# A change to a kernel

A Trainium2 kernel in raw Bass. Each change is traced through the code before it is run; then its result is given, and at the end why.

## The inputs

From the reference program:

~~~python
kernel_name = 'mk_seq_postln_d1_jaxref_r4_d61c99'
~~~

The reference program's inputs, by name, type and shape:

~~~text
L0_attn_x: float32 [8, 1024, 512]
L0_attn_wq: float32 [512, 512]
L0_attn_wk: float32 [512, 512]
L0_attn_wv: float32 [512, 512]
L0_attn_wout: float32 [512, 512]
L0_attn_lambda_q1: float32 [64]
L0_attn_lambda_q2: float32 [64]
L0_attn_lambda_k1: float32 [64]
L0_attn_lambda_k2: float32 [64]
L0_attn_subln_weight: float32 [128]
L0_ffn_gate_w: float32 [64, 512]
L0_ffn_w1: float32 [64, 352, 512]
L0_ffn_w2: float32 [64, 512, 352]
L0_ffn_w3: float32 [64, 352, 512]
L0_ffn_sw1: float32 [704, 512]
L0_ffn_sw2: float32 [512, 704]
L0_ffn_sw3: float32 [704, 512]
~~~

## The kernel

This version passes the check below. Parts that the changes do not touch are left out, as marked.

~~~python
from contextlib import ExitStack
import numpy as np
import concourse.bass as bass
from concourse import mybir
F32 = mybir.dt.float32
F32R = mybir.dt.float32r
BF16 = mybir.dt.bfloat16
I32 = mybir.dt.int32
U32 = mybir.dt.uint32
ALU = mybir.AluOpType
ACT = mybir.ActivationFunctionType
AX = mybir.AxisListType
P = 128
BATCH, SEQ, DIM = 8, 1024, 512
TOKENS = BATCH * SEQ
KD = DIM // P
HALF = 64
SUBS = DIM // HALF
HEADS = SUBS // 2
VD = 2 * HALF
FREQ = HALF // 2
GROUP = P // FREQ
LAMBDA_INIT = 0.8 - 0.6 * float(np.exp(-0.3 * 12))
SCALE = 1.0 / (128**-0.5)
EPS = 1e-5
EXPERTS, TOPK, CAP, INTER = 64, 6, 128, 352
SHARED = 704
CHUNK = 512
DMA = 16
class Stage:
    def __init__(self, nc, name):
        self.nc, self.name, self.stack = nc, name, ExitStack()
    def __enter__(self):
        return self
    def __exit__(self, *error):
        return self.stack.__exit__(*error)
    def sbuf(self, name, shape, dt=F32):
        return self.stack.enter_context(self.nc.sbuf_tensor(f"{self.name}_{name}", shape, dt))
    def psum(self, name, shape, dt=F32):
        return self.stack.enter_context(self.nc.psum_tensor(f"{self.name}_{name}", shape, dt))
    def sem(self, name):
        return self.stack.enter_context(self.nc.semaphore(f"{self.name}_{name}"))
def split_product(nc, out, lhs, rhs, first, last):
    nc.tensor.matmul(out, lhs[0], rhs[0], start=first, stop=False)
    nc.tensor.matmul(out, lhs[0], rhs[1], start=False, stop=False)
    return nc.tensor.matmul(out, lhs[1], rhs[0], start=False, stop=last)
def project(nc, x_t, w_qk, w_v, rope_plain, rope_cross, q_parts, k_parts, v_parts):
    x_view = x_t.rearrange("(k p) t -> p k t", p=P)
    with Stage(nc, "proj") as st:
# ... lines 50 to 83 left out
        PAIRS = 2 * SUBS // GROUP
        VT = CHUNK // P
        chunks = 2 * BATCH
        with nc.Block() as block:
# ... lines 88 to 152 left out
            def _(dve):
# ... lines 154 to 161 left out
                def qk_low(c, m):
                    dve.wait_ge(hi_done, PAIRS * c + m + 1)
                    nc.vector.tensor_tensor(out_lo[m % 2][:], turned[m % 2][:], out_hi[m % 2][:].bitcast(F32), ALU.subtract).then_inc(lo_done, 1)
                def v_low(c, m):
                    dve.wait_ge(v_hi_done, VT * c + m + 1)
                    nc.vector.tensor_tensor(v_out[m % 2][:, :, 1, :], ps_v[m % 2][:], v_out[m % 2][:, :, 0, :].bitcast(F32), ALU.subtract).then_inc(v_lo_done, 1)
                with dve.Fori(0, BATCH) as b:
                    for half in range(2):
# ... lines 170 to 172 left out
                        for m in range(PAIRS):
# ... lines 174 to 177 left out
                            for src, table, dst, sem in ((0, plain, by_real, real_done), (1, cross, by_imag, imag_done)):
                                nc.vector.tensor_tensor(
                                    dst[i][:],
                                    ps_qk[i][:, src : src + 1, :].to_broadcast([P, 2, CHUNK]),
                                    table[m // 2][:, :, cols],
                                    ALU.mult,
                                ).then_inc(sem if src == 0 else qk_read, 1)
                            dve.wait_ge(real_done, n + 1)
                            dve.wait_ge(qk_read, n + 3)
                            nc.vector.tensor_tensor(turned[i][:], by_real[i][:], by_imag[i][:], ALU.add).then_inc(turned_done, 1)
                            if m:
                                qk_low(c, m - 1)
# ... lines 190 to 220 left out
                                    (x_hi[half][:, k, toks], x_lo[half][:, k, toks]),
                                    (wv[0][:, k, :], wv[1][:, k, :]),
                                    k == 0, k == KD - 1)
                            last.then_inc(v_done, 1)
def attend(nc, q_parts, k_parts, v_parts, x, lambdas, subln, w_out, gate_t, ident_in, before_in, empty_slots, x1, x1_parts, total, slots):
    TILES = SEQ // P
    QT = 4
    QUADS = 2 * HEADS
    STEPS = QUADS * QT
    DIFF, TURN, LOW, VALUE, BACK, SQUARE, OUT, GATE, ROUTE, PLACE, SLOT = 1, 2, 3, 6, 9, 10, 24, 28, 30, 32, 34
    VALUE_TILES = [(0, 1, 2, 3), (4, 5, 6), (7,)]
    HALF_TILES = TILES // 2
    LOADS_QK = 8
    BIG = 1.0e6
    with Stage(nc, "att") as st:
        q_buf = [st.sbuf(f"q{i}", [P, 2, CHUNK], F32R) for i in range(2)]
        k_buf = [st.sbuf(f"k{i}", [P, 2, SEQ], F32R) for i in range(2)]
        v_buf = [st.sbuf(f"v{i}", [P, TILES, 2 * VD], F32R) for i in range(2)]
        prob = [[st.sbuf(f"prob{s}{i}", [P, SEQ]) for i in range(2)] for s in range(2)]
# ... lines 240 to 268 left out
        before = st.sbuf("before", [P, P], BF16)
        ones = st.sbuf("ones", [P, P], BF16)
        zeros = st.sbuf("zeros", [P, DIM])
        iota_i = st.sbuf("iota_i", [P, EXPERTS], I32)
        iota = st.sbuf("iota", [P, EXPERTS])
        token_i = st.sbuf("token_i", [P, 1], I32)
        token = st.sbuf("token", [P, 1])
# ... lines 276 to 280 left out
        x_in = [st.sbuf(f"x_in{i}", [P, DIM]) for i in range(2)]
        summed = st.sbuf("summed", [P, DIM])
        stats = st.sbuf("stats", [P, 6])
        mean_var = st.sbuf("mean_var", [P, 2])
        var_eps = st.sbuf("var_eps", [P, 1])
        neg_mean = st.sbuf("neg_mean", [P, 1])
# ... lines 287 to 294 left out
        top_val = st.sbuf("top_val", [P, 8])
        top_idx = st.sbuf("top_idx", [P, 8], U32)
        chosen = [st.sbuf(f"chosen{i}", [P, TOPK]) for i in range(2)]
        hit = st.sbuf("hit", [P, TOPK, EXPERTS])
# ... lines 299 to 303 left out
        hit_pos = st.sbuf("hit_pos", [P, TOPK, EXPERTS])
        pos_k = st.sbuf("pos_k", [P, TOPK])
# ... lines 306 to 315 left out
        POS = slice(P, P + EXPERTS)
        weights_in, lam_loaded, consts_in, pads_out = (st.sem(n) for n in ("weights_in", "lam_loaded", "consts_in", "pads_out"))
        held = st.sem("held")
# ... lines 319 to 332 left out
        y_done, sum_done, stats_done, mv_done = (st.sem(n) for n in ("y_done", "sum_done", "stats_done", "mv_done"))
        ln_step, ln_done, x1_done = st.sem("ln_step"), st.sem("ln_done"), st.sem("x1_done")
# ... lines 335 to 338 left out
        route_step, chosen_done, hit_step, mask_done = (st.sem(n) for n in ("route_step", "chosen_done", "hit_step", "mask_done"))
        pos_done, pos_read, seen_done, hit_pos_done, pos_k_done = (st.sem(n) for n in ("pos_done", "pos_read", "seen_done", "hit_pos_done", "pos_k_done"))
        slot_step, slot_done, token_done, entry_free = (st.sem(n) for n in ("slot_step", "slot_done", "token_done", "entry_free"))
        scattered = [st.sem(f"scattered{i}") for i in range(QT)]
        SETUP_POOL, SETUP_DVE = 6, 8
        ROUTE_STEPS, HIT_STEPS, SLOT_STEPS, RMS_STEPS, LN_STEPS = 4, 3, 4, 4, 3
        SCATTER = DMA * TOPK
        TILES_ALL = TOKENS // P
        def turns(mode):
            return range(SLOT - QT + 1 if mode == "last" else STEPS)
        def live(mode, jl, lag):
            return jl >= lag if mode == "first" else jl < lag if mode == "last" else True
        def quad(b, jl, lag):
            return QUADS * b + (jl - lag) // QT, (jl - lag) // QT % QUADS
        def tile(b, jl, lag):
            at = (jl - lag) // QT
            return TILES * b + at, at % TILES, TILES // 2 * b + at // 2
        def wait_past(eng, sem, value):
            if not isinstance(value, int) or value > 0:
                eng.wait_ge(sem, value)
        def load_qk(sp, b, q):
            th, h, i = q // HEADS, q % HEADS, q % 2
            own = slice(th * CHUNK, th * CHUNK + CHUNK)
            for s in range(2):
                src = slice((2 * h + s) * FREQ, (2 * h + s + 1) * FREQ)
                for ri in range(2):
                    at = s * HALF + ri * FREQ
                    sp.dma_start(q_buf[i][at : at + FREQ].bitcast(F32), q_parts[b, :, ri, src, own].rearrange("l f t -> f l t")).then_inc(qk_in[i], DMA)
                    sp.dma_start(k_buf[i][at : at + FREQ].bitcast(F32), k_parts[b, :, ri, src, :].rearrange("l f t -> f l t")).then_inc(qk_in[i], DMA)
        def load_v(sp, b, q):
            sp.dma_start(v_buf[q % 2][:].bitcast(F32), v_parts[b, q % HEADS].rearrange("(t p) c -> p t c", p=P)).then_inc(v_in[q % 2], DMA)
        def sp_turns(sp, b, mode):
            for jl in turns(mode):
# ... lines 372 to 388 left out
                if live(mode, jl, OUT):
                    n, k, pair = tile(b, jl, OUT)
                    if t == 0:
                        wait_past(sp, sum_done, n - 1)
                        sp.sem_inc(held, 1)
                        sp.dma_start(x_in[k % 2][:], x[bass.ds(n * P, P), :]).then_inc(x_loaded[k % 2], DMA)
# ... lines 395 to 399 left out
        def pe_turns(pe, b, mode):
            for jl in turns(mode):
# ... lines 402 to 434 left out
                if i < len(VALUE_TILES) and live(mode, jl, VALUE):
                    qn, q = quad(b, jl, VALUE)
                    if i == 0:
                        pe.wait_ge(hi_done, QT * (qn + 1))
                        pe.wait_ge(lo_done, QT * (qn + 1))
                        pe.wait_ge(lo2_done, QT * (qn + 1))
                        pe.wait_ge(v_in[q % 2], DMA * (QUADS // 2 * b + (jl - VALUE) // QT // 2 + 1))
                        wait_past(pe, raw_done, qn)
                    for c in VALUE_TILES[i]:
# ... lines 444 to 465 left out
        def pe_turn_heads(pe, b, jl):
            n, _, _ = tile(b, jl, OUT)
            pe.wait_ge(normed_done, n + 1)
            wait_past(pe, score_done, n)
            for h in range(HEADS):
                last = nc.tensor.transpose(ps_m[:, h * P : h * P + P], normed[:, h, :], ident[:])
            last.then_inc(at_done, 1)
        def pe_product(pe, b, jl):
            n, _, _ = tile(b, jl, OUT)
            pe.wait_ge(weight_step, 3)
            pe.wait_ge(at_lo_done, n + 1)
            for e in range(KD):
                last = split_product(nc, ps_m[:], (heads_t[0][:, e, :], heads_t[1][:, e, :]), (wo[0][:, e, :], wo[1][:, e, :]), e == 0, e == KD - 1)
            last.then_inc(y_done, 1)
        def pe_turn_x1(pe, b, jl):
            n, k, _ = tile(b, jl, OUT)
            pe.wait_ge(sum_done, n + 1)
            pe.wait_ge(x1_done, n + 1)
            for c in range(KD):
                last = nc.tensor.transpose(ps_m[:, c * P : c * P + P], x1_buf[k % 2][:, c * P : c * P + P], ident[:])
            last.then_inc(xt_done, 1)
# ... lines 487 to 502 left out
        def act_turns(act, b, mode):
            for jl in turns(mode):
# ... lines 505 to 511 left out
                if live(mode, jl, LOW):
                    _, q = quad(b, jl, LOW)
                    t = (jl - LOW) % QT
                    act.wait_ge(rest_done, STEPS * b + jl - LOW + 1)
                    nc.scalar.copy(diff_lo[q % 2][:, HALF_TILES:, t * P : t * P + P], ps_t[:, HALF_TILES:, :]).then_inc(lo2_done, 1)
                if mode == "first" and jl == QUADS:
# ... lines 518 to 520 left out
                if live(mode, jl, 0):
                    for s in range(2):
                        exp(act, b, jl, s)
                if piece == 0 and live(mode, jl, GATE):
                    act.wait_ge(lmax_done, n)
                    wait_past(act, route_step, ROUTE_STEPS * (n - 1))
                    nc.scalar.activation(score_exp[:], ps_m[:, 0:EXPERTS], ACT.Exp, bias=logit_max[:], accum_out=score_sum[:]).then_inc(score_done, 1)
                if piece == 3 and live(mode, jl, OUT):
                    act.wait_ge(xt_done, n + 1)
                    wait_past(act, gate_done, n)
                    wait_past(act, parts_stored, DMA * n)
                    nc.scalar.copy(x1_t[:, 0], ps_m[:].rearrange("p (h t) -> p h t", t=P)).then_inc(xt_hi_done, 1)
                if live(mode, jl, TURN):
                    qn, q = quad(b, jl, TURN)
                    t = (jl - TURN) % QT
                    act.wait_ge(t_done, STEPS * b + jl - TURN + 1)
                    wait_past(act, value_done, qn - 1)
                    nc.scalar.copy(diff_hi[q % 2][:, :, t * P : t * P + P], ps_t[:]).then_inc(hi_done, 1)
                if piece == BACK % QT and live(mode, jl, BACK):
                    _, q = quad(b, jl, BACK)
                    act.wait_ge(back_done, quad(b, jl, BACK)[0] + 1)
                    nc.scalar.copy(raw[:, q // HEADS, :, q % HEADS, :], ps_o[:].rearrange("p (t d) -> p t d", d=VD)).then_inc(raw_done, 1)
                if live(mode, jl, SQUARE):
                    qn, q = quad(b, jl, SQUARE)
                    h, par, t = q % HEADS, q // HEADS, (jl - SQUARE) % QT
                    act.wait_ge(raw_done, qn + 1)
                    wait_past(act, square_done, STEPS * b + jl - SQUARE)
                    nc.scalar.activation(square_junk[:], raw[:, par, t, h, :], ACT.Square, scale=VD**-0.5, accum_out=squares[:, par, t, h : h + 1]).then_inc(square_done, 1)
                if piece == 2 and live(mode, jl, OUT):
                    act.wait_ge(ln_done, n + 1)
                    wait_past(act, x1_stored[k % 2], 2 * DMA * pair)
                    wait_past(act, xt_done, n - 1)
                    nc.scalar.activation(x1_buf[k % 2][:], summed[:], ACT.Identity, bias=shift[:], scale=rstd[:]).then_inc(x1_done, 1)
                if piece == 0 and live(mode, jl, OUT):
                    act.wait_ge(at_done, n + 1)
                    wait_past(act, y_done, n)
                    nc.scalar.copy(heads_t[0][:], ps_m[:].rearrange("p (h t) -> p h t", t=P)).then_inc(at_hi_done, 1)
        def exp(act, b, jl, s):
            j, i = STEPS * b + jl, jl % 2
            act.wait_ge(max_done[s], j + 1)
            wait_past(act, diff_done, j - 1)
            if s == 0:
                q, t = jl // QT, jl % QT
                wait_past(act, normed_done, TILES * (b - 1) + QT * (q // HEADS) + t + 1)
                total = mass0[:, q // HEADS, t, q % HEADS : q % HEADS + 1]
            else:
                total = mass1[:, i : i + 1]
            nc.scalar.activation(prob[s][i][:], ps_s[s][:], ACT.Exp, bias=neg_max[:, s, i : i + 1], accum_out=total).then_inc(exp_done[s], 1)
        def dve_turns(dve, b, mode):
            for jl in turns(mode):
                piece = jl % QT
                n, k, pair = tile(b, jl, OUT)
                if live(mode, jl, LOW):
                    _, q = quad(b, jl, LOW)
                    t = (jl - LOW) % QT
                    own = (slice(None), slice(0, HALF_TILES), slice(t * P, t * P + P))
                    dve.wait_ge(hi_done, STEPS * b + jl - LOW + 1)
                    nc.vector.tensor_tensor(diff_lo[q % 2][own], ps_t[:, 0:HALF_TILES, :], diff_hi[q % 2][own].bitcast(F32), ALU.subtract).then_inc(lo_done, 1)
                if piece == 1 and live(mode, jl, OUT):
                    dve.wait_ge(at_hi_done, n + 1)
                    nc.vector.tensor_tensor(heads_t[1][:], ps_m[:].rearrange("p (h t) -> p h t", t=P), heads_t[0][:].bitcast(F32), ALU.subtract).then_inc(at_lo_done, 1)
                if live(mode, jl, DIFF):
                    i = (jl - DIFF) % 2
                    j = STEPS * b + jl - DIFF
                    q1, t1 = (jl - DIFF) // QT % QUADS, (jl - DIFF) % QT
                    dve.wait_ge(exp_done[1], j + 1)
                    nc.vector.reciprocal(mass1_inv[:, i : i + 1], mass1[:, i : i + 1]).then_inc(inv_done, 1)
                if piece == 2 and live(mode, jl, ROUTE):
                    dve_route(dve, b, jl, 0)
                if live(mode, jl, 0):
                    row_max(dve, b, jl, 0)
                if piece == 2 and live(mode, jl, ROUTE):
                    dve_route(dve, b, jl, 1)
                if live(mode, jl, 0):
                    row_max(dve, b, jl, 1)
                if piece == 0 and live(mode, jl, PLACE):
                    read_positions(dve, tile(b, jl, PLACE)[0], live(mode, jl, GATE))
                if piece == 0 and live(mode, jl, GATE):
                    dve.wait_ge(gate_done, n)
                    nc.vector.tensor_reduce(logit_max[:], ps_m[:, 0:EXPERTS], AX.X, ALU.max, negate=True).then_inc(lmax_done, 1)
                if live(mode, jl, DIFF):
                    dve.wait_ge(inv_done, j + 1)
                    nc.vector.scalar_tensor_tensor(weight2[:, i : i + 1], mass1_inv[:, i : i + 1], mass0[:, q1 // HEADS, t1, q1 % HEADS : q1 % HEADS + 1], neg_lam[:], ALU.mult, ALU.mult).then_inc(weight_done, 1)
                if piece == 2 and live(mode, jl, ROUTE):
                    dve_route(dve, b, jl, 2)
                if live(mode, jl, DIFF):
                    dve.wait_ge(weight_done, j + 1)
                    wait_past(dve, t_done, j - 1)
                    nc.vector.scalar_tensor_tensor(diff[i][:], prob[1][i][:], weight2[:, i : i + 1], prob[0][i][:], ALU.mult, ALU.add).then_inc(diff_done, 1)
                if piece == 1 and live(mode, jl, OUT):
                    dve.wait_ge(y_done, n + 1)
                    dve.wait_ge(x_loaded[k % 2], DMA * (pair + 1))
                    wait_past(dve, x1_done, n)
                    nc.vector.tensor_tensor(summed[:], ps_m[:], x_in[k % 2][:], ALU.add).then_inc(sum_done, 1)
                    dve.wait_ge(sum_done, n + 1)
                    nc.vector.bn_stats(stats[:], summed[:]).then_inc(stats_done, 1)
                    dve.wait_ge(stats_done, n + 1)
                    wait_past(dve, ln_done, n)
                    dve.sem_inc(held, 1)
                    nc.vector.bn_aggr(mean_var[:], stats[:]).then_inc(mv_done, 1)
                if piece == 2 and live(mode, jl, SLOT):
                    r = tile(b, jl, SLOT)[0]
                    dve.wait_ge(hit_pos_done, r + 1)
                    nc.vector.tensor_reduce(pos_k[:], hit_pos[:], AX.X, ALU.add).then_inc(pos_k_done, 1)
                if piece == 3 and live(mode, jl, OUT):
                    dve.wait_ge(xt_hi_done, n + 1)
                    nc.vector.tensor_tensor(x1_t[:, 1], ps_m[:].rearrange("p (h t) -> p h t", t=P), x1_t[:, 0].bitcast(F32), ALU.subtract).then_inc(xt_lo_done, 1)
        def dve_route(dve, b, jl, place):
            r, k, _ = tile(b, jl, ROUTE)
            done = ROUTE_STEPS * r
            if place == 0:
                dve.wait_ge(score_done, r + 1)
                nc.vector.reciprocal(score_inv[:], score_sum[:]).then_inc(route_step, 1)
                wait_past(dve, chosen_done, r)
                dve.sem_inc(held, 1)
                nc.vector.max(top_val[:], score_exp[:]).then_inc(route_step, 1)
            if place == 1:
                dve.wait_ge(route_step, done + 2)
                dve.sem_inc(held, 1)
                nc.vector.max_index(top_idx[:], top_val[:], score_exp[:]).then_inc(route_step, 1)
                dve.wait_ge(entry_free, r + 1)
                nc.vector.tensor_scalar(entry[k % QT][:, :, 1], top_val[:, 0:TOPK], score_inv[:], None, ALU.mult).then_inc(route_step, 1)
            if place == 2:
                dve.wait_ge(route_step, done + 3)
                wait_past(dve, hit_pos_done, r)
                nc.vector.tensor_tensor(
                    hit[:], iota[:].unsqueeze(1).to_broadcast([P, TOPK, EXPERTS]),
                    top_idx[:, 0:TOPK].unsqueeze(2).to_broadcast([P, TOPK, EXPERTS]), ALU.is_equal).then_inc(hit_step, 1)
        def read_positions(dve, n, gated):
            dve.wait_ge(pos_done, n + 1)
            if gated:
                dve.wait_ge(gate_done, n + 2)
            nc.vector.tensor_copy(pos[:], ps_m[:, POS]).then_inc(pos_read, 1)
            nc.vector.tensor_tensor(mask_seen[:], mask_seen[:], mask[:], ALU.add).then_inc(seen_done, 1)
        def row_max(dve, b, jl, s):
            i = jl % 2
            dve.wait_ge(s_done[s], STEPS * b + jl + 1)
            nc.vector.tensor_reduce(neg_max[:, s, i : i + 1], ps_s[s][:], AX.X, ALU.max, negate=True).then_inc(max_done[s], 1)
        def pool_norm(pool, n, par, t, j):
            pool.wait_ge(exp_done[0], j + 1)
            nc.gpsimd.tensor_tensor(mass_squared[:], mass0[:, par, t, :], mass0[:, par, t, :], ALU.mult).then_inc(rms_step, 1)
            pool.wait_ge(rms_step, RMS_STEPS * n + 1)
            nc.gpsimd.tensor_tensor(eps_mass[:], mass_squared[:], eps_col[:], ALU.mult).then_inc(rms_step, 1)
            pool.wait_ge(rms_step, RMS_STEPS * n + 2)
            pool.wait_ge(square_done, j + 1)
            nc.gpsimd.tensor_tensor(rms_sum[:], squares[:, par, t, :], eps_mass[:], ALU.add).then_inc(rms_step, 1)
            pool.wait_ge(rms_step, RMS_STEPS * n + 3)
            nc.gpsimd.tensor_tensor(rms[:], rms_sum[:], pow_col[:], ALU.pow).then_inc(rms_step, 1)
            pool.wait_ge(rms_step, RMS_STEPS * n + 4)
            wait_past(pool, at_done, n)
            nc.gpsimd.tensor_tensor(normed[:], raw[:, par, t, :, :], rms[:].unsqueeze(2).to_broadcast([P, HEADS, VD]), ALU.mult).then_inc(normed_done, 1)
        def pool_tiles(pool, b, final):
            for k in range(TILES):
                n = TILES * b + k
                early = n if isinstance(b, int) else TILES
                pool.wait_ge(mv_done, n + 1)
                wait_past(pool, x1_done, n)
                nc.gpsimd.tensor_tensor(var_eps[:], mean_var[:, 1:2], eps_col[:, 0:1], ALU.add).then_inc(ln_step, 1)
                nc.gpsimd.tensor_tensor(neg_mean[:], zeros[:, 0:1], mean_var[:, 0:1], ALU.subtract).then_inc(ln_step, 1)
                pool.wait_ge(ln_step, LN_STEPS * n + 2)
                nc.gpsimd.tensor_tensor(rstd[:], var_eps[:], pow_col[:, 0:1], ALU.pow).then_inc(ln_step, 1)
                pool.wait_ge(ln_step, LN_STEPS * n + 3)
                nc.gpsimd.tensor_tensor(shift[:], neg_mean[:], rstd[:], ALU.mult).then_inc(ln_done, 1)
                if early >= QT:
                    pool.wait_ge(scattered[k % QT], SCATTER * (2 * b + (k - QT) // QT + 1))
                    pool.sem_inc(entry_free, 1)
                if early >= 1:
                    pool_choose(pool, n - 1, (k - 1) % 2)
                if k < TILES - 1:
                    par, t = (k + 1) // QT, (k + 1) % QT
                    pool_norm(pool, n + 1, par, t, STEPS * b + QT * HEADS * par + QT * (HEADS - 1) + t)
                elif not final:
                    pool_norm(pool, n + 1, 0, 0, STEPS * (b + 1) + QT * (HEADS - 1))
                if early >= 2:
                    pool_scatter(pool, n - 2, k - 2)
                if early >= 1:
                    pool_hit_pos(pool, n - 1)
        def pool_hit_pos(pool, n):
            pool.wait_ge(pos_read, n + 1)
            pool.wait_ge(hit_step, HIT_STEPS * (n + 1))
            wait_past(pool, pos_k_done, n)
            nc.gpsimd.tensor_tensor(hit_pos[:], hit[:], pos[:].unsqueeze(1).to_broadcast([P, TOPK, EXPERTS]), ALU.mult).then_inc(hit_pos_done, 1)
        def pool_choose(pool, n, par):
            pool.wait_ge(route_step, ROUTE_STEPS * n + 3)
            pool.sem_inc(held, 1)
            nc.gpsimd.tensor_copy(chosen[par][:], top_idx[:, 0:TOPK]).then_inc(chosen_done, 1)
            pool.wait_ge(hit_step, HIT_STEPS * n + 1)
            nc.gpsimd.tensor_tensor(hit3[:], hit[:, 0 : TOPK // 2, :], hit[:, TOPK // 2 :, :], ALU.add).then_inc(hit_step, 1)
            pool.wait_ge(hit_step, HIT_STEPS * n + 2)
            nc.gpsimd.tensor_tensor(hit2[:], hit3[:, 0, :], hit3[:, 1, :], ALU.add).then_inc(hit_step, 1)
            pool.wait_ge(hit_step, HIT_STEPS * n + 3)
            pool.wait_ge(seen_done, n + 1)
            nc.gpsimd.tensor_tensor(mask[:], hit2[:], hit3[:, 2, :], ALU.add).then_inc(mask_done, 1)
        def pool_scatter(pool, n, at):
            par, four = at % 2, at % QT
            done = SLOT_STEPS * n
            pool.wait_ge(chosen_done, n + 1)
            pool.wait_ge(pos_k_done, n + 1)
            pool.sem_inc(held, 1)
            nc.gpsimd.tensor_scalar(over[:], pos_k[:], float(CAP), BIG, ALU.is_ge, ALU.mult).then_inc(slot_step, 1)
            nc.gpsimd.tensor_scalar(first_slot[:], chosen[par][:], float(CAP), None, ALU.mult).then_inc(slot_step, 1)
            nc.gpsimd.tensor_copy(entry[four][:, :, 0], token[:].to_broadcast([P, TOPK])).then_inc(token_done, 1)
            pool.wait_ge(slot_step, done + 2)
            nc.gpsimd.tensor_tensor(slot_f[:], first_slot[:], pos_k[:], ALU.add).then_inc(slot_step, 1)
            pool.wait_ge(token_done, 2 * n + 1)
            pool.sem_inc(held, 1)
            nc.gpsimd.tensor_scalar(token[:], token[:], float(P), None, ALU.add).then_inc(token_done, 1)
            pool.wait_ge(slot_step, done + 3)
            nc.gpsimd.tensor_tensor(slot_sum[:], slot_f[:], over[:], ALU.add).then_inc(slot_step, 1)
            pool.wait_ge(slot_step, done + 4)
            pool.sem_inc(held, 1)
            nc.gpsimd.tensor_copy(slot[four][:], slot_sum[:]).then_inc(slot_done, 1)
            pool.wait_ge(route_step, ROUTE_STEPS * (n + 1))
            pool.wait_ge(token_done, 2 * n + 2)
            pool.wait_ge(slot_done, n + 1)
            pool.sem_inc(held, 1)
            for c in range(TOPK):
                nc.gpsimd.indirect_dma_start(
                    slots, bass.IndirectOffsetOnAxis(ap=slot[four][:, c : c + 1], axis=0), entry[four][:, c, :], None,
                    bounds_check=EXPERTS * CAP - 1, oob_is_err=False,
                ).then_inc(scattered[four], DMA)
        with nc.Block() as block:
# ... lines 743 to 767 left out
            def _(pe):
                pe.wait_ge(consts_in, 2 * DMA)
                pe.wait_ge(before_done, 2)
                pe.wait_ge(setup_dve, SETUP_DVE)
                pe_turns(pe, 0, "first")
                with pe.Fori(1, BATCH) as b:
                    pe_turns(pe, b, "steady")
                pe_turns(pe, BATCH, "last")
            @block.scalar
            def _(act):
                act.wait_ge(setup_dve, 2)
                nc.scalar.activation(lam_exp[:], lam_sum[:], ACT.Exp).then_inc(setup_act, 1)
                act_turns(act, 0, "first")
                with act.Fori(1, BATCH) as b:
                    act_turns(act, b, "steady")
                act_turns(act, BATCH, "last")
            @block.vector
            def _(dve):
# ... lines 786 to 791 left out
                dve.wait_ge(setup_dve, 1)
                nc.vector.tensor_reduce(lam_sum[:], lam_prod[:], AX.X, ALU.add).then_inc(setup_dve, 1)
                nc.vector.memset(ones[:], 1.0).then_inc(setup_dve, 1)
                nc.vector.memset(mask_seen[:], 0.0).then_inc(setup_dve, 1)
                dve.wait_ge(setup_pool, SETUP_POOL)
                nc.vector.tensor_copy(iota[:], iota_i[:]).then_inc(setup_dve, 1)
                nc.vector.tensor_copy(token[:], token_i[:]).then_inc(setup_dve, 1)
                dve.wait_ge(setup_act, 1)
# ... lines 800 to 807 left out
            @block.gpsimd
            def _(pool):
                pool.sem_inc(entry_free, QT)
                nc.gpsimd.memset(zeros[:], 0.0).then_inc(setup_pool, 1)
                nc.gpsimd.memset(pow_col[:], -0.5).then_inc(setup_pool, 1)
                nc.gpsimd.memset(eps_col[:], EPS).then_inc(setup_pool, 1)
                nc.gpsimd.iota(iota_i[:], [[1, EXPERTS]], base=0, channel_multiplier=0).then_inc(setup_pool, 1)
                nc.gpsimd.iota(token_i[:], [[0, 1]], base=0, channel_multiplier=1).then_inc(setup_pool, 1)
                nc.gpsimd.memset(square_junk[:], 0.0).then_inc(setup_pool, 1)
                pool.wait_ge(setup_pool, SETUP_POOL)
                pool.wait_ge(pads_out, 3 * DMA)
                pool.wait_ge(weights_in, 3 * DMA)
                pool.wait_ge(setup_dve, SETUP_DVE)
                nc.gpsimd.tensor_tensor(wo_raw[:], wo_raw[:], subln_col[:].unsqueeze(2).to_broadcast([P, KD, DIM]), ALU.mult).then_inc(weight_step, 1)
                pool.wait_ge(setup_act, 3)
                nc.gpsimd.tensor_tensor(wo[1][:], wo_raw[:], wo[0][:].bitcast(F32), ALU.subtract).then_inc(weight_step, 1)
                nc.gpsimd.tensor_tensor(gate[1][:], gate_raw[:], gate[0][:].bitcast(F32), ALU.subtract).then_inc(weight_step, 1)
                pool_norm(pool, 0, 0, 0, QT * (HEADS - 1))
                pool_tiles(pool, 0, False)
                with pool.Fori(1, BATCH - 1) as b:
                    pool_tiles(pool, b, False)
                pool_tiles(pool, BATCH - 1, True)
                pool_choose(pool, TILES_ALL - 1, (TILES_ALL - 1) % 2)
                pool_scatter(pool, TILES_ALL - 2, TILES_ALL - 2)
                pool_hit_pos(pool, TILES_ALL - 1)
                pool_scatter(pool, TILES_ALL - 1, TILES_ALL - 1)
def experts(nc, x1, x1_parts, slots, w13_t, w2_t, sw13_t, sw2_t, ident_in, total):
    FULL = SHARED // P
    REST = SHARED - FULL * P
    UNITS = FULL + 1
    GROUPS = TOKENS // CHUNK
    PER = EXPERTS // GROUPS
    TT = CHUNK // P
    HT = -(-INTER // P)
    LAST = INTER - (HT - 1) * P
    assert REST == HALF
    with Stage(nc, "exp") as st:
# ... lines 845 to 870 left out
        const_in, table_in, shared_in = st.sem("const_in"), st.sem("table_in"), st.sem("shared_in")
        held = st.sem("held")
        split_hi, split_lo = st.sem("split_hi"), st.sem("split_lo")
        table_t, table_done = st.sem("table_t"), st.sem("table_done")
# ... lines 875 to 888 left out
        PLAN = [["0:", 0, 1], [2, 3, 4], [5, "z0", "z1"], ["z2", "z3:", "z3"]]
        def load_x(sp, g):
            sp.dma_start(
                x_t[:].rearrange("p t l c w -> p t (l c w)").bitcast(F32),
                x1_parts[bass.ds(g * TT, TT)].rearrange("t p w -> p t w")).then_inc(xt_in, DMA)
        def load_w13(sp, e):
            sp.dma_start(w13_raw[:], w13_t[e].rearrange("(k p) n -> p k n", p=P)).then_inc(w13_in, DMA)
        def load_w2(sp, e):
            sp.dma_start(w2_raw[:, 0 : HT - 1, :], w2_t[e, 0 : (HT - 1) * P, :].rearrange("(k p) n -> p k n", p=P)).then_inc(w2_in, DMA)
            sp.dma_start(w2_raw[0:LAST, HT - 1, :], w2_t[e, (HT - 1) * P : INTER, :]).then_inc(w2_in, DMA)
        def w13_high(act, e):
            act.wait_ge(w13_in, DMA * (e + 1))
            nc.scalar.copy(w13[0][:], w13_raw[:]).then_inc(w13_hi_done, 1)
        def w2_high(act, e):
            act.wait_ge(w2_in, 2 * DMA * (e + 1))
            nc.scalar.copy(w2[0][:, 0 : HT - 1, :], w2_raw[:, 0 : HT - 1, :])
            nc.scalar.copy(w2[0][0:LAST, HT - 1, :], w2_raw[0:LAST, HT - 1, :]).then_inc(w2_hi_done, 1)
        def w13_low(dve, e):
            dve.wait_ge(w13_hi_done, e + 1)
            nc.vector.tensor_tensor(w13[1][:], w13_raw[:], w13[0][:].bitcast(F32), ALU.subtract).then_inc(w13_lo_done, 1)
        def w2_low(dve, e):
            dve.wait_ge(w2_hi_done, e + 1)
            full, rest = (slice(0, P), slice(0, HT - 1)), (slice(0, LAST), HT - 1)
            nc.vector.tensor_tensor(w2[1][full], w2_raw[full], w2[0][full].bitcast(F32), ALU.subtract)
            nc.vector.tensor_tensor(w2[1][rest], w2_raw[rest], w2[0][rest].bitcast(F32), ALU.subtract).then_inc(w2_lo_done, 1)
# ... lines 914 to 1013 left out
        def act_unit(act, g, u):
            if isinstance(u, int):
                n = UNITS * g + u
                w = P if u < FULL else REST
                act.wait_ge(up_done, n + 1 + UNITS)
                act.wait_ge(hid_done, n + 1)
                nc.scalar.activation(silu[u % 2][0:w, :], ps_ab[u % 2][0:w, 0, :], ACT.Silu).then_inc(silu_done, 1)
                act.wait_ge(hid_done, n + 3)
                if u == 0:
                    act.wait_ge(z_done, TT * (g + 1))
                nc.scalar.copy(hid_hi[0:w, u, :], hid[u % 2][0:w, :]).then_inc(hid_hi_done, 1)
# ... lines 1025 to 1058 left out
        def pick(pool, e, r):
            i = r % 2
            nc.gpsimd.tensor_copy(rows[r][:], row_of[:, bass.ds(e, 1)]).then_inc(row_picked, 1)
            nc.gpsimd.tensor_copy(gates[i][:], gate_of[:, bass.ds(e, 1)]).then_inc(gate_picked, 1)
            pool.wait_ge(row_picked, e + 1)
            pool.wait_ge(xet_done, e)
            pool.sem_inc(held, 1)
            nc.gpsimd.indirect_dma_start(
                xe[i][:], None, x1, bass.IndirectOffsetOnAxis(ap=rows[r][:, 0:1], axis=0),
                bounds_check=TOKENS + CAP - 1, oob_is_err=False,
            ).then_inc(gathered[i], DMA)
        def z_tiles(r):
            return [int(u[1]) for u in PLAN[r] if isinstance(u, str) and u[0] == "z" and u[-1] != ":"]
        def pool_after(pool, g, r):
            pool.wait_ge(added, DMA * (PER * g + r + 1))
            pool.sem_inc(ye_free, 1)
            for t in z_tiles(r):
                pool.wait_ge(z_read, TT * g + t + 1 + TT)
                pool.sem_inc(held, 1)
                nc.gpsimd.dma_start(total[bass.ds(g * CHUNK + t * P, P), :], z_buf[t][:], accum_op=ALU.add).then_inc(z_added, DMA)
        def pool_z_free(pool, g, r):
            if z_tiles(r):
                pool.wait_ge(z_added, DMA * (TT * g + z_tiles(r)[-1] + 1))
                pool.sem_inc(z_free, len(z_tiles(r)))
# ... lines 1083 to 1144 left out
            def _(act):
                act.sem_inc(ye_done, 1)
                for i in range(2):
                    act.wait_ge(shared_in, (2 + 4 * i) * DMA)
                    nc.scalar.copy(sw13[0][:, :, i * SHARED : (i + 1) * SHARED], w13_raw[:]).then_inc(split_hi, 1)
                    nc.scalar.copy(sw2[0][:, 3 * i : 3 * i + 3, :], w2_raw[:]).then_inc(split_hi, 1)
                w13_high(act, 0)
                with act.Fori(0, GROUPS - 1) as g:
                    act_group(act, g, False)
                act_group(act, GROUPS - 1, True)
# ... lines 1155 to 1190 left out
def finish(nc, total, out):
    TT = 4
    GROUPS = TOKENS // (P * TT)
    BUFS = 4
    total_v, out_v = (t[0:TOKENS, :].rearrange("(g p t) d -> g p t d", p=P, t=TT) for t in (total, out))
    with Stage(nc, "fin") as st:
        a = [st.sbuf(f"a{i}", [P, TT, DIM]) for i in range(BUFS)]
        o = [st.sbuf(f"o{i}", [P, TT, DIM]) for i in range(BUFS)]
        stats = [st.sbuf(f"stats{i}", [P, TT, 6]) for i in range(BUFS)]
        mean_var = [st.sbuf(f"mean_var{i}", [P, TT, 2]) for i in range(BUFS)]
# ... lines 1201 to 1209 left out
        held = st.sem("held")
        stats_done, mv_done, const_done = st.sem("stats_done"), st.sem("mv_done"), st.sem("const_done")
        pool_step, ready, normed = st.sem("pool_step"), st.sem("ready"), st.sem("normed")
        with nc.Block() as block:
            @block.sync
            def _(sp):
                with sp.Fori(0, GROUPS // BUFS) as gg:
                    for i in range(BUFS):
                        g = BUFS * gg + i
                        sp.wait_ge(normed, g + 1)
                        sp.dma_start(a[i][:], total_v[g]).then_inc(loaded[i], DMA)
            @block.vector
            def _(dve):
                with dve.Fori(0, GROUPS // BUFS) as gg:
                    for i in range(BUFS):
                        g = BUFS * gg + i
                        dve.wait_ge(loaded[i], DMA * (gg + 1))
                        for t in range(TT):
                            last = nc.vector.bn_stats(stats[i][:, t, :], a[i][:, t, :])
                        last.then_inc(stats_done, 1)
                        dve.wait_ge(stats_done, g + 1)
                        dve.sem_inc(held, 1)
                        for t in range(TT):
                            last = nc.vector.bn_aggr(mean_var[i][:, t, :], stats[i][:, t, :])
                        last.then_inc(mv_done, 1)
            @block.gpsimd
            def _(pool):
# ... lines 1237 to 1240 left out
                with pool.Fori(0, GROUPS // BUFS) as gg:
                    for i in range(BUFS):
                        g = BUFS * gg + i
                        pool.wait_ge(mv_done, g + 1)
                        pool.wait_ge(normed, g + 1)
                        nc.gpsimd.tensor_tensor(var_eps[i][:], mean_var[i][:, :, 1], eps_col[:], ALU.add).then_inc(pool_step, 1)
                        nc.gpsimd.tensor_tensor(neg_mean[i][:], zeros[:], mean_var[i][:, :, 0], ALU.subtract).then_inc(pool_step, 1)
                        pool.wait_ge(pool_step, 3 * g + 2)
                        nc.gpsimd.tensor_tensor(rstd[i][:], var_eps[i][:], pow_col[:], ALU.pow).then_inc(pool_step, 1)
# ... lines 1250 to 1268 left out
def layer(nc, x, x_t, w_qk, w_v, w_out, lambdas, subln, gate_t, w13_t, w2_t, sw13_t, sw2_t, rope, ident, before, empty_slots, out):
    q_parts = nc.dram_tensor("q_parts", (BATCH, 2, 2, SUBS * FREQ, SEQ), F32).ap()
    k_parts = nc.dram_tensor("k_parts", (BATCH, 2, 2, SUBS * FREQ, SEQ), F32).ap()
    v_parts = nc.dram_tensor("v_parts", (BATCH, HEADS, SEQ, 2 * VD), F32).ap()
    x1 = nc.dram_tensor("x1", (TOKENS + CAP, DIM), F32).ap()
    x1_parts = nc.dram_tensor("x1_parts", (TOKENS // P, P, 2 * DIM), F32).ap()
    total = nc.dram_tensor("total", (TOKENS + CAP, DIM), F32).ap()
    slots = nc.dram_tensor("slots", (EXPERTS * CAP, 2), F32).ap()
    project(nc, x_t, w_qk, w_v, (rope[0], rope[2]), (rope[1], rope[3]), q_parts, k_parts, v_parts)
    attend(nc, q_parts, k_parts, v_parts, x, lambdas, subln, w_out, gate_t, ident, before, empty_slots, x1, x1_parts, total, slots)
    experts(nc, x1, x1_parts, slots, w13_t, w2_t, sw13_t, sw2_t, ident, total)
    finish(nc, total, out)
def shape_constants():
    inv = 1.0 / 10000.0 ** (np.arange(0, HALF, 2)[: HALF // 2].astype(np.float64) / HALF)
    angle = np.outer(np.arange(SEQ), inv)
    cos = np.tile(np.cos(angle).astype(np.float32).T, (GROUP, 1))
    sin = np.tile(np.sin(angle).astype(np.float32).T, (GROUP, 1))
    plain, cross = np.stack([cos, sin], 1), np.stack([-sin, cos], 1)
    rope = np.stack([plain * np.float32(SCALE), cross * np.float32(SCALE), plain, cross])
    ident = np.eye(P, dtype=np.float32)
    before = np.triu(np.ones((P, P), np.float32), 1)
    empty = np.zeros((EXPERTS * CAP, 2), np.float32)
    empty[:, 0] = TOKENS + np.tile(np.arange(CAP), EXPERTS)
    return {"rope": np.ascontiguousarray(rope), "ident": ident, "before": before, "empty_slots": empty}
def by_rotation(w):
    w = w.reshape(SUBS // GROUP, GROUP, FREQ, 2, DIM)
    return w.transpose(0, 3, 1, 2, 4).reshape(DIM, DIM).T
def kernel(**inputs):
# ... lines 1297 to 1319 left out
    for name, value in arrays.items():
        arrays[name] = value = np.ascontiguousarray(value)
        args[name] = nc.dram_tensor(f"in_{name}", value.shape, mybir.dt.from_np(value.dtype), kind="ExternalInput").ap()
    out = nc.dram_tensor("out", (TOKENS, DIM), F32, kind="ExternalOutput").ap()
# ... lines 1324 to 1327 left out
~~~

## The check

Each version is built for the chip and then run in the instruction-level simulator with its race detector on. The run must end, and the outputs must be finite and agree with the reference within bounds. A version can fail by a data race, a semaphore race, a deadlock, NaN or inf, wrong values, a read of memory that it has not written, or a refusal by the build. The simulator fills memory that was never written with NaN and refuses most reads of bytes that still belong to an earlier tile.

## Change 1, to the kernel above

~~~diff
--- before.py
+++ after.py
@@ -227,7 +227,7 @@
     QT = 4
     QUADS = 2 * HEADS
     STEPS = QUADS * QT
-    DIFF, TURN, LOW, VALUE, BACK, SQUARE, OUT, GATE, ROUTE, PLACE, SLOT = 1, 2, 3, 6, 9, 10, 24, 28, 30, 32, 34
+    DIFF, TURN, LOW, VALUE, BACK, SQUARE, OUT, GATE, ROUTE, HIT, PLACE, SLOT = 1, 2, 3, 6, 9, 10, 24, 28, 30, 31, 32, 36
     VALUE_TILES = [(0, 1, 2, 3), (4, 5, 6), (7,)]
     HALF_TILES = TILES // 2
     LOADS_QK = 8
@@ -585,14 +585,27 @@
                     q1, t1 = (jl - DIFF) // QT % QUADS, (jl - DIFF) % QT
                     dve.wait_ge(exp_done[1], j + 1)
                     nc.vector.reciprocal(mass1_inv[:, i : i + 1], mass1[:, i : i + 1]).then_inc(inv_done, 1)
+                if live(mode, jl, 0):
+                    row_max(dve, b, jl, 0)
+                    row_max(dve, b, jl, 1)
+                if piece == 2 and live(mode, jl, OUT):
+                    dve.wait_ge(sum_done, n + 1)
+                    nc.vector.bn_stats(stats[:], summed[:]).then_inc(stats_done, 1)
                 if piece == 2 and live(mode, jl, ROUTE):
                     dve_route(dve, b, jl, 0)
-                if live(mode, jl, 0):
-                    row_max(dve, b, jl, 0)
+                if piece == 2 and live(mode, jl, OUT):
+                    dve.wait_ge(stats_done, n + 1)
+                    wait_past(dve, ln_done, n)
+                    dve.sem_inc(held, 1)
+                    nc.vector.bn_aggr(mean_var[:], stats[:]).then_inc(mv_done, 1)
                 if piece == 2 and live(mode, jl, ROUTE):
                     dve_route(dve, b, jl, 1)
-                if live(mode, jl, 0):
-                    row_max(dve, b, jl, 1)
+                if piece == 3 and live(mode, jl, HIT):
+                    dve_hit(dve, b, jl)
+                if piece == 0 and live(mode, jl, SLOT):
+                    r = tile(b, jl, SLOT)[0]
+                    dve.wait_ge(hit_pos_done, r + 2)
+                    nc.vector.tensor_reduce(pos_k[:], hit_pos[:], AX.X, ALU.add).then_inc(pos_k_done, 1)
                 if piece == 0 and live(mode, jl, PLACE):
                     read_positions(dve, tile(b, jl, PLACE)[0], live(mode, jl, GATE))
                 if piece == 0 and live(mode, jl, GATE):
@@ -601,8 +614,6 @@
                 if live(mode, jl, DIFF):
                     dve.wait_ge(inv_done, j + 1)
                     nc.vector.scalar_tensor_tensor(weight2[:, i : i + 1], mass1_inv[:, i : i + 1], mass0[:, q1 // HEADS, t1, q1 % HEADS : q1 % HEADS + 1], neg_lam[:], ALU.mult, ALU.mult).then_inc(weight_done, 1)
-                if piece == 2 and live(mode, jl, ROUTE):
-                    dve_route(dve, b, jl, 2)
                 if live(mode, jl, DIFF):
                     dve.wait_ge(weight_done, j + 1)
                     wait_past(dve, t_done, j - 1)
@@ -612,16 +623,6 @@
                     dve.wait_ge(x_loaded[k % 2], DMA * (pair + 1))
                     wait_past(dve, x1_done, n)
                     nc.vector.tensor_tensor(summed[:], ps_m[:], x_in[k % 2][:], ALU.add).then_inc(sum_done, 1)
-                    dve.wait_ge(sum_done, n + 1)
-                    nc.vector.bn_stats(stats[:], summed[:]).then_inc(stats_done, 1)
-                    dve.wait_ge(stats_done, n + 1)
-                    wait_past(dve, ln_done, n)
-                    dve.sem_inc(held, 1)
-                    nc.vector.bn_aggr(mean_var[:], stats[:]).then_inc(mv_done, 1)
-                if piece == 2 and live(mode, jl, SLOT):
-                    r = tile(b, jl, SLOT)[0]
-                    dve.wait_ge(hit_pos_done, r + 1)
-                    nc.vector.tensor_reduce(pos_k[:], hit_pos[:], AX.X, ALU.add).then_inc(pos_k_done, 1)
                 if piece == 3 and live(mode, jl, OUT):
                     dve.wait_ge(xt_hi_done, n + 1)
                     nc.vector.tensor_tensor(x1_t[:, 1], ps_m[:].rearrange("p (h t) -> p h t", t=P), x1_t[:, 0].bitcast(F32), ALU.subtract).then_inc(xt_lo_done, 1)
@@ -640,12 +641,13 @@
                 nc.vector.max_index(top_idx[:], top_val[:], score_exp[:]).then_inc(route_step, 1)
                 dve.wait_ge(entry_free, r + 1)
                 nc.vector.tensor_scalar(entry[k % QT][:, :, 1], top_val[:, 0:TOPK], score_inv[:], None, ALU.mult).then_inc(route_step, 1)
-            if place == 2:
-                dve.wait_ge(route_step, done + 3)
-                wait_past(dve, hit_pos_done, r)
-                nc.vector.tensor_tensor(
-                    hit[:], iota[:].unsqueeze(1).to_broadcast([P, TOPK, EXPERTS]),
-                    top_idx[:, 0:TOPK].unsqueeze(2).to_broadcast([P, TOPK, EXPERTS]), ALU.is_equal).then_inc(hit_step, 1)
+        def dve_hit(dve, b, jl):
+            r, _, _ = tile(b, jl, HIT)
+            dve.wait_ge(route_step, ROUTE_STEPS * r + 3)
+            dve.wait_ge(hit_pos_done, r + 1)
+            nc.vector.tensor_tensor(
+                hit[:], iota[:].unsqueeze(1).to_broadcast([P, TOPK, EXPERTS]),
+                top_idx[:, 0:TOPK].unsqueeze(2).to_broadcast([P, TOPK, EXPERTS]), ALU.is_equal).then_inc(hit_step, 1)
         def read_positions(dve, n, gated):
             dve.wait_ge(pos_done, n + 1)
             if gated:
@@ -684,13 +686,13 @@
                 if early >= QT:
                     pool.wait_ge(scattered[k % QT], SCATTER * (2 * b + (k - QT) // QT + 1))
                     pool.sem_inc(entry_free, 1)
-                if early >= 1:
-                    pool_choose(pool, n - 1, (k - 1) % 2)
                 if k < TILES - 1:
                     par, t = (k + 1) // QT, (k + 1) % QT
                     pool_norm(pool, n + 1, par, t, STEPS * b + QT * HEADS * par + QT * (HEADS - 1) + t)
                 elif not final:
                     pool_norm(pool, n + 1, 0, 0, STEPS * (b + 1) + QT * (HEADS - 1))
+                if early >= 1:
+                    pool_choose(pool, n - 1, (k - 1) % 2)
                 if early >= 2:
                     pool_scatter(pool, n - 2, k - 2)
                 if early >= 1:
@@ -698,7 +700,7 @@
         def pool_hit_pos(pool, n):
             pool.wait_ge(pos_read, n + 1)
             pool.wait_ge(hit_step, HIT_STEPS * (n + 1))
-            wait_past(pool, pos_k_done, n)
+            pool.wait_ge(pos_k_done, n + 1)
             nc.gpsimd.tensor_tensor(hit_pos[:], hit[:], pos[:].unsqueeze(1).to_broadcast([P, TOPK, EXPERTS]), ALU.mult).then_inc(hit_pos_done, 1)
         def pool_choose(pool, n, par):
             pool.wait_ge(route_step, ROUTE_STEPS * n + 3)
@@ -715,7 +717,7 @@
             par, four = at % 2, at % QT
             done = SLOT_STEPS * n
             pool.wait_ge(chosen_done, n + 1)
-            pool.wait_ge(pos_k_done, n + 1)
+            pool.wait_ge(pos_k_done, n + 2)
             pool.sem_inc(held, 1)
             nc.gpsimd.tensor_scalar(over[:], pos_k[:], float(CAP), BIG, ALU.is_ge, ALU.mult).then_inc(slot_step, 1)
             nc.gpsimd.tensor_scalar(first_slot[:], chosen[par][:], float(CAP), None, ALU.mult).then_inc(slot_step, 1)
@@ -814,6 +816,7 @@
                 nc.gpsimd.iota(iota_i[:], [[1, EXPERTS]], base=0, channel_multiplier=0).then_inc(setup_pool, 1)
                 nc.gpsimd.iota(token_i[:], [[0, 1]], base=0, channel_multiplier=1).then_inc(setup_pool, 1)
                 nc.gpsimd.memset(square_junk[:], 0.0).then_inc(setup_pool, 1)
+                nc.gpsimd.memset(hit_pos[:], 0.0).then_inc(hit_pos_done, 1)
                 pool.wait_ge(setup_pool, SETUP_POOL)
                 pool.wait_ge(pads_out, 3 * DMA)
                 pool.wait_ge(weights_in, 3 * DMA)
~~~

### Trace

**Step 1. The diff, hunk by hunk.**
- Constants: new `HIT = 31`; `SLOT` goes from 34 to 36, so `turns("last")` goes from `range(31)` to `range(33)`.
- `dve_turns`: both `row_max` calls come first. `bn_stats` and `bn_aggr` (`summed`, `stats`, `mean_var`; `sum_done`, `stats_done`, `ln_done`, `mv_done`) move from piece 1 to piece 2. `dve_hit` is placed at piece 3. The `pos_k` reduce moves to piece 0 and waits `hit_pos_done >= r + 2`.
- `dve_route(..., 2)` is removed. Its body becomes `dve_hit`, with `hit_pos_done >= r + 1` in place of `wait_past(..., r)`.
- `pool_tiles`: `pool_norm` now precedes `pool_choose`.
- `pool_hit_pos`: `pos_k_done >= n + 1` in place of `n`.
- `pool_scatter`: `pos_k_done >= n + 2` in place of `n + 1`.
- Pool setup: `memset(hit_pos)` increments `hit_pos_done` by 1.

**Step 2. Loop limits.** `STEPS` is 32, and `turns("first")` and `turns("steady")` give 0..31. For `SLOT`, `tile(1, 4, 36)` is `(4-36)//4 = -8`, so n = 0. At the end, jl = 32 in "last" satisfies `jl < 36` and piece 0, and gives `8*8 - 1 = 63`, the last tile. For `HIT`, jl = 31 in "first" gives tile 0, jl = 3 at b = 1 gives `(3-31)//4 = -7`, tile 1, and jl = 27 in "last" gives tile 63. At jl = 32 in "last" the `OUT`, `GATE` and step-0 branches are all dead. Each tile is served once.

**Step 3. Layer norm move.** Can `summed` be overwritten before `bn_stats` reads it? Tile 0 is summed at jl = 25, and `bn_stats` runs at jl = 26 behind `dve.wait_ge(sum_done, n + 1)`. Tile 1's sum runs at jl = 29 behind `wait_past(dve, x1_done, n)` with n = 1. That x1 needs `ln_done >= 1`, which needs `mv_done >= 1`, which follows `bn_aggr` of tile 0. So `summed` and `stats` are both drained by then. `bn_aggr` waits `stats_done >= n + 1`, which is the semaphore that the Trainium skill's VectorE page asks for in a same-engine read after write. `mean_var` is protected by `wait_past(dve, ln_done, n)`. In steady mode, `tile(b, 2, 24)` and `tile(b, 1, 24)` both give `-6`, the same tile. This move holds.

**Step 4. Row maxima and route places 0 and 1.** `row_max` keeps its `s_done[s]` wait inside. `dve_route` place 1 keeps `route_step >= done + 2`. `top_idx` of tile 1 is written at global step 34. The hit of tile 0 is earlier on the DVE queue, at step 31, so place 1's wait `route_step >= done + 2`, met by the later max of tile 1, covers it, and the Pool's copy of `top_idx` is covered by `wait_past(dve, chosen_done, r)` in place 0. Nothing opens there.

**Step 5. Pool order.** Does `pool_norm` ahead of `pool_choose` block the Pool? In tile 1 it is `pool_norm(2)`, which needs `at_done >= 2` (turn of heads for tile 1, near step 28), `square_done`, and `exp_done[0]` at a step of batch 0. `pool_choose(0)` then needs `route_step >= 3` (step 30) and `hit_step >= 1` (step 31). The Pool can reach both without a cycle, given the printed waits.

**Step 6. Counts of `hit_pos_done`.** The memset makes it 1, and `pool_hit_pos(n)` makes it n + 2. `dve_hit(r)` waits r + 1: for r = 0 that is the memset, for r = 1 it is 2, meaning `pool_hit_pos(0)` has read `hit`. The reduce of tile r waits r + 2, its own product. These values agree with the memset's extra increment.

**Step 7. Counts of `pos_k_done`.** The same shift by one appears in its waits: `pool.wait_ge(pos_k_done, n + 1)` before product n and `pool.wait_ge(pos_k_done, n + 2)` before scatter n. Who supplies the extra 1? The only printed increment is in `nc.vector.tensor_reduce(pos_k[:], hit_pos[:], ...).then_inc(pos_k_done, 1)`. The diff adds no `pos_k_done` increment. The `memset(hit_pos)` increments `hit_pos_done`, not this one.

Might a left-out setup line of the block supply it? In the passing code `pool_scatter(0)` waited `pos_k_done >= 1` and then read `pos_k`. An extra increment at setup would have met that wait before the reduce, leaving `pos_k` read before it was written; `chosen_done` there is the Pool's own count and orders nothing on the DVE. The hunk offsets (13, 11, 1, 2, 2, 2, 2) also add up with no hidden change between the hunks. So the count starts at 0.

**Step 8. First trip by hand.** `pool_tiles(pool, 0, False)`, k = 0: `early` is 0, no choose, no product; `pool_norm(1)` runs. k = 1: ln of tile 1, `pool_norm(2)`, `pool_choose(0)`, then `pool_hit_pos(0)`. `pos_read >= 1` comes at global step 32 and `hit_step >= 3` is met. Then `pos_k_done >= 1` is awaited while the value is 0.

On the DVE, step 35 (b = 1, jl = 3) is `dve_hit` with r = 1, waiting `hit_pos_done >= 2`; the value is 1, and only `pool_hit_pos(0)` raises it. Behind it in the queue stands step 36, the reduce of tile 0, which would make `pos_k_done` 1 but itself waits `hit_pos_done >= 2`.

So Pool waits on the DVE's reduce, and the DVE waits on the Pool's product. Even without `dve_hit`, the reduce alone closes the cycle.

**Step 9. Remaining places.** `pool_scatter(0)` would need 2, one reduce later, but is never reached. After the last reduce the count would be 64, and `pool_scatter(63)` would ask for 65, a second unmet wait. Parts of `pe_turns`, `act_turns` and `sp_turns` are left out; no new order in them is assumed, and they cannot raise `pos_k_done` without contradicting step 7.

**Step 10. Weighing.** No race or unwritten read was found on the way to step 35. The stall at `pool_hit_pos(0)` does not depend on timing: both waits are exact counts and neither side has another source. The forecast is a hang of the Pool and DVE early in batch 1, with the other engines stopping behind them.

Verdict before the run: it deadlocks (chance of passing: 3 in 100).

### Result

The version passed the check. It also gave the right result on a Trainium2 chip.

## Why change 1 passed

A near version read memory that it had not written, or went out of bounds:

~~~text
RuntimeError: Attempt to read data for sbuf tensor att_hit_pos (id: 117) accessed memory that's uninitialized
~~~

From that version to this one:

~~~diff
--- before.py
+++ after.py
@@ -605,5 +605,5 @@
                 if piece == 0 and live(mode, jl, SLOT):
                     r = tile(b, jl, SLOT)[0]
-                    dve.wait_ge(hit_pos_done, r + 1)
+                    dve.wait_ge(hit_pos_done, r + 2)
                     nc.vector.tensor_reduce(pos_k[:], hit_pos[:], AX.X, ALU.add).then_inc(pos_k_done, 1)
                 if piece == 0 and live(mode, jl, PLACE):
@@ -645,5 +645,5 @@
             r, _, _ = tile(b, jl, HIT)
             dve.wait_ge(route_step, ROUTE_STEPS * r + 3)
-            wait_past(dve, hit_pos_done, r)
+            dve.wait_ge(hit_pos_done, r + 1)
             nc.vector.tensor_tensor(
                 hit[:], iota[:].unsqueeze(1).to_broadcast([P, TOPK, EXPERTS]),
@@ -701,5 +701,5 @@
             pool.wait_ge(pos_read, n + 1)
             pool.wait_ge(hit_step, HIT_STEPS * (n + 1))
-            wait_past(pool, pos_k_done, n)
+            pool.wait_ge(pos_k_done, n + 1)
             nc.gpsimd.tensor_tensor(hit_pos[:], hit[:], pos[:].unsqueeze(1).to_broadcast([P, TOPK, EXPERTS]), ALU.mult).then_inc(hit_pos_done, 1)
         def pool_choose(pool, n, par):
@@ -718,5 +718,5 @@
             done = SLOT_STEPS * n
             pool.wait_ge(chosen_done, n + 1)
-            pool.wait_ge(pos_k_done, n + 1)
+            pool.wait_ge(pos_k_done, n + 2)
             pool.sem_inc(held, 1)
             nc.gpsimd.tensor_scalar(over[:], pos_k[:], float(CAP), BIG, ALU.is_ge, ALU.mult).then_inc(slot_step, 1)
@@ -817,4 +817,5 @@
                 nc.gpsimd.iota(token_i[:], [[0, 1]], base=0, channel_multiplier=1).then_inc(setup_pool, 1)
                 nc.gpsimd.memset(square_junk[:], 0.0).then_inc(setup_pool, 1)
+                nc.gpsimd.memset(hit_pos[:], 0.0).then_inc(hit_pos_done, 1)
                 pool.wait_ge(setup_pool, SETUP_POOL)
                 pool.wait_ge(pads_out, 3 * DMA)
~~~

With `SLOT = 36`, the reduce is live at b = 1, jl = 0, because `live` returns True for every turn in "steady". There `tile(1, 0, 36)` gives 8 + (0 - 36)//4 = -1, a tile that does not exist. The deciding rule comes from the code: this turn must read defined bytes, and its extra increment must be counted.

With r = -1, `dve.wait_ge(hit_pos_done, r + 2)` waits for 1, which `memset(hit_pos[:], 0.0).then_inc(hit_pos_done, 1)` supplies. The reduce then raises `pos_k_done` to 1. `pool_hit_pos(0)` waits for exactly that 1, so it cannot overwrite `hit_pos` during the extra read. Its product makes `hit_pos_done` 2, which releases `dve_hit` of tile 1 and the reduce of tile 0. `pool_scatter(0)` waits for 2, the real reduce. The reduce runs 7 × 8 + 9 = 65 times, which meets the last scatter's 63 + 2.

The near version waited for r + 1 = 0 and had no memset. The first reduce passed at once and read bytes never written; the message names `att_hit_pos`, and this turn is the evident reader. Its `pos_k_done >= n + 1` wait in `pool_scatter` also counted the extra increment as tile 0's; what that would do is not run.

The trace in hindsight. The forecast was wrong. Step 2 broke first. It tried `tile(1, 4, 36)` and declared "Each tile is served once", without trying jl = 0, where piece is 0, "steady" is always live and the tile is -1. That one evaluation would have shown an extra reduce.

Step 7 correctly found that no other line raises `pos_k_done`, but assumed that its one increment first runs for tile 0. Step 8 therefore skipped global step 32, where the extra reduce waits for 1, has it from the memset, and raises `pos_k_done` to 1 before `dve_hit` of tile 1 is reached. The cycle does not exist.

Step 9's total of 64 is 65, so the final wait is met. Step 6 traced the `hit_pos_done` values correctly but did not ask why a zero-filled `hit_pos` was needed. In the kernel before, `SLOT = 34` with piece 2 began at jl = 2, where (2 - 34)//4 = -8 gives tile 0, so there was no extra turn.

To carry over. When a change moves a pipeline lag past a multiple of the loop length plus the piece offset, evaluate the tile index at the first steady turn and count all executions including the last mode. Where every wait on a semaphore shifts by one, look for a turn with index -1 before calling the increment missing.
